# A change to a kernel

A Trainium2 kernel in Tile for eight cores. Each change is traced through the code before it is run; then its result is given, and at the end why.

## The inputs

From the reference program:

~~~python
kernel_name = 'mk_adj_preln_d1_adj_r2_890202'
_drawn_inputs = setup_float32
def setup_float32(seed: int=0):
    np.random.seed(seed)
    _w = jnp.asarray
    def _rec_inputs():
        import jax
        import jax.numpy as jnp
        _gk = jax.random.key(0)
        x = -0.0005207 + 1.001 * jax.random.normal(jax.random.fold_in(_gk, 1), (8192, 128), jnp.float32)
        _a = jax.random.bernoulli(jax.random.fold_in(_gk, 2), 0.000976562, (8192, 8192))
        _a = jnp.logical_or(_a, jnp.swapaxes(_a, -1, -2))
        _a = jnp.logical_or(_a, jnp.eye(8192, dtype=bool))
        _af = _a.astype(jnp.float32)
        _af = _af * jax.random.uniform(jax.random.fold_in(_gk, 3), (8192, 8192), jnp.float32, 0.05, 1)
        adj = _af
        return (x, adj)
    x, adj = _rec_inputs()
    def _L0_gnn_setup():
        import jax, jax.numpy as jnp
        import numpy as np
        N = 8192
        IN_DIM = 128
        OUT_DIM = 128
        def _message(X, A, W):
            deg = jnp.sum(A, axis=1, keepdims=True)
            A_norm = A / jnp.where(deg > 0, deg, 1.0)
            return A_norm @ X @ W
        key = jax.random.key(0)
        k1, k2, k3, k4 = jax.random.split(key, 4)
        X = jax.random.normal(k1, (N, IN_DIM), dtype=jnp.float32)
        A = jax.random.uniform(k2, (N, N), dtype=jnp.float32)
        W_in = jax.random.normal(k3, (IN_DIM, OUT_DIM), dtype=jnp.float32) / np.sqrt(IN_DIM)
        W_out = jax.random.normal(k4, (IN_DIM, OUT_DIM), dtype=jnp.float32) / np.sqrt(IN_DIM)
        return {'X': X, 'A': A, 'W_in': W_in, 'W_out': W_out}
    _L0_gnn_all = _L0_gnn_setup()
    _L0_gnn_in = {k: v for k, v in _L0_gnn_all.items() if k in ('W_in', 'W_out')}
    del _L0_gnn_all
    return {'x': x, 'adj': adj, 'L0_gnn_W_in': _L0_gnn_in['W_in'], 'L0_gnn_W_out': _L0_gnn_in['W_out']}
def setup_float32(seed=0):
    import zlib
    import numpy as np
    out = dict(_drawn_inputs(seed))
    spreads = {}
    factors = {}
    for name, (base, spread) in spreads.items():
        noise = np.random.default_rng([zlib.crc32(name.encode()), seed]).standard_normal(out[name].shape)
        drawn = base * np.exp(spread * noise) if base else spread * noise
        out[name] = jnp.asarray(drawn.astype(out[name].dtype))
    for name, factor in factors.items():
        out[name] = (out[name] * factor).astype(out[name].dtype)
    return out
def setup_inputs():
    return {k: jnp.asarray(v).astype(jnp.bfloat16) for k, v in setup_float32(0).items()}
~~~

## The kernel

This version passes the check below.

~~~python
import concourse.bass as bass
import concourse.tile as tile
from concourse import mybir
from concourse.masks import make_identity
from concourse.replica_groups import get_cc_xor_peer_info
from contextlib import ExitStack
FP32 = mybir.dt.float32
BF16 = mybir.dt.bfloat16
U32 = mybir.dt.uint32
ALU = mybir.AluOpType
ACTF = mybir.ActivationFunctionType
GROUPS = [list(range(8))]
EPS = 1e-5
W = 130
RING = 6
def input_shard_spec():
    return {}
def kernel(tc, ins, outs):
    nc = tc.nc
    x, adj = ins["x"], ins["adj"]
    w_in, w_out = ins["L0_gnn_W_in"], ins["L0_gnn_W_out"]
    out = outs[0]
    with ExitStack() as es:
        const = es.enter_context(tc.tile_pool(name="const", bufs=1))
        lpool = es.enter_context(tc.tile_pool(name="lpool", bufs=RING))
        tpool = es.enter_context(tc.tile_pool(name="tpool", bufs=2))
        spool = es.enter_context(tc.tile_pool(name="spool", bufs=3))
        zpool = es.enter_context(tc.tile_pool(name="zpool", bufs=2))
        ps = es.enter_context(
            tc.tile_pool(name="ps", bufs=1, space=bass.MemoryType.PSUM)
        )
        xs = const.tile([128, 4, 256], BF16, name="xs")
        xv = x[:, :].rearrange("(g k c q s) d -> c k g q (s d)", g=4, k=4, c=8, s=2)
        def load_x(eng, core, k):
            return eng.dma_start(
                out=xs[:, k, :],
                in_=xv[bass.ds(core, 1), k, :, :, :].rearrange("o g q e -> (o g) q e"),
            )
        av = adj[:, :].rearrange(
            "(a t c r s) (g k j) -> c t k g r s a j", a=4, t=4, c=8, s=2, g=4, k=4
        )
        gran = [(kp, t2) for kp in range(4) for t2 in range(4)]
        lt = {n: lpool.tile([128, 2, 4, 512], BF16, name="lt") for n in gran[0:2]}
        index = nc.sync.alloc_register("core_index")
        for arm in tc.SwitchCoreId([mybir.EngineType.SP, mybir.EngineType.Pool], n=512):
            rank = arm.logical % 8
            for k, eng in ((0, nc.sync), (1, nc.gpsimd)):
                eng.dma_start(out=xs[:, k, :], in_=xv[rank, k, :, :, :])
            for kp, t2 in gran[0:2]:
                for s in range(2):
                    for g in range(4):
                        nc.sync.dma_start(
                            out=lt[kp, t2][32 * g : 32 * g + 32, s, :, :],
                            in_=av[rank, t2, kp, g, :, s, :, :],
                        )
            nc.sync.dma_start(out=xs[:, 2, :], in_=xv[rank, 2, :, :, :])
            nc.sync.reg_mov(index, rank)
        pid = nc.sync.snap(index, min_val=0, max_val=7)
        wi = const.tile([128, 128], BF16, name="wi")
        wo = const.tile([128, 128], BF16, name="wo")
        epst = const.tile([128, 1], FP32, name="epst")
        nc.gpsimd.memset(epst[:], EPS)
        warm = const.tile([128, 1], FP32, name="warm")
        nc.scalar.activation(warm[:], epst[:], ACTF.Sqrt)
        def load(kp, t2):
            t = lpool.tile([128, 2, 4, 512], BF16, name="lt")
            lt[kp, t2] = t
            for g in range(4):
                nc.sync.dma_start(
                    out=t[32 * g : 32 * g + 32, :, :, :],
                    in_=av[bass.ds(pid, 1), t2, kp, g, :, :, :, :].rearrange(
                        "o r s a j -> (o r) s a j"
                    ),
                )
        idle = const.tile([128, 512], BF16, name="idle")
        nc.vector.memset(idle[:], 0.0)
        def keep_warm(n):
            pw = ps.tile([128, 512], FP32, name="z3")
            for _ in range(n):
                nc.tensor.matmul(
                    pw[:], lhsT=idle[:, 0:128], rhs=idle[:], start=True, stop=True
                )
        keep_warm(9)
        ident = const.tile([128, 128], BF16, name="ident")
        make_identity(nc, ident[:])
        sel = const.tile([128, 2, 4, 32], BF16, name="sel")
        for a in range(2):
            rows = slice(64 * a, 64 * a + 64)
            nc.gpsimd.tensor_copy(
                sel[rows, :, :, :],
                ident[rows, rows]
                .rearrange("p (j r) -> p j r", j=2)[:, :, None, :]
                .to_broadcast([64, 2, 4, 32]),
            )
        nc.gpsimd.dma_start(out=wi[:], in_=w_in[:, :])
        gall = const.tile([128, 4, 8, 2 * W], BF16, name="gall")
        zrecv = [const.tile([128, 8, 256], BF16, name=f"zrecv{k}") for k in range(4)]
        oall = const.tile([128, 4, 8, 256], BF16, name="oall")
        cs = [const.tile([128, 8, 2, 2], FP32, name=f"cs{n}") for n in range(3)]
        crecv = [
            const.tile([128, 8, 2, 2], FP32, name=f"crecv{n}") for n in range(3)
        ]
        cc = es.enter_context(
            tc.collective(
                replica_groups=GROUPS,
                shared_outs=[gall[:], *[z[:] for z in zrecv], oall[:], *[c[:] for c in crecv]],
                sems=15,
            )
        )
        st = const.tile([128, 8, 6], FP32, name="st")
        mv = const.tile([128, 8, 2], FP32, name="mv")
        rstd = const.tile([128, 8], FP32, name="rstd")
        hh = spool.tile([128, 2, 8, 128], BF16, name="scr")
        hn, hT = hh[:, 0, :, :], hh[:, 1, :, :]
        h4 = const.tile([128, 4, 8, 128], BF16, name="h4")
        gmine = const.tile([128, 4, 2, W], BF16, name="gmine")
        nc.gpsimd.memset(gmine[:, :, :, 128:130], 1.0)
        def stats(kp):
            for t in (2 * kp, 2 * kp + 1):
                d0 = 128 * (t % 2)
                nc.vector.bn_stats(st[:, t, :], xs[:, kp, d0 : d0 + 128])
            for t in (2 * kp, 2 * kp + 1):
                nc.vector.bn_aggr(mv[:, t, :], st[:, t, :])
        def root(t0, t1):
            return nc.scalar.activation(
                rstd[:, t0:t1], mv[:, t0:t1, 1], ACTF.Sqrt, bias=epst[:]
            )
        def recip(t0, t1):
            return nc.vector.reciprocal(rstd[:, t0:t1], rstd[:, t0:t1])
        def scale(kp, eng):
            for t in (2 * kp, 2 * kp + 1):
                d0 = 128 * (t % 2)
                last = eng.tensor_scalar(
                    hn[:, t, :],
                    xs[:, kp, d0 : d0 + 128],
                    mv[:, t, 0:1],
                    rstd[:, t : t + 1],
                    op0=ALU.subtract,
                    op1=ALU.mult,
                )
            return last
        pts, phs, pgs = {}, {}, {}
        def turn(kps, bank):
            pts[kps] = ps.tile([128, 2 * len(kps), 128], BF16, name=bank)
            for n, kp in enumerate(kps):
                for s in range(2):
                    nc.tensor.transpose(
                        pts[kps][:, 2 * n + s, :], hn[:, 2 * kp + s, :], ident[:]
                    )
        def spread(kp, banks):
            for half in range(2):
                phs[kp, half] = ps.tile([128, 2, 256], FP32, name=banks[half])
            for j in range(2):
                for half in range(2):
                    rows = slice(64 * half, 64 * half + 64)
                    nc.tensor.matmul(
                        phs[kp, half][:, j, :],
                        lhsT=sel[rows, j, :, :].rearrange("p g r -> p (g r)"),
                        rhs=hn[rows, 2 * kp : 2 * kp + 2, :].rearrange(
                            "p t d -> p (t d)"
                        ),
                        start=True,
                        stop=True,
                        tile_position=(64 * half, 0),
                    )
        def keep_columns(kps):
            nc.scalar.activation(
                hT[:, 2 * kps[0] : 2 * kps[-1] + 2, :], pts[kps][:], ACTF.Relu
            )
        def keep_rows(kp, a2, on_dve=False):
            dst = h4[:, 2 * a2 : 2 * a2 + 2, 2 * kp : 2 * kp + 2, :].rearrange(
                "p a t d -> p a (t d)"
            )
            if on_dve:
                nc.vector.tensor_scalar(dst, phs[kp, a2][:], 0.0, None, op0=ALU.max)
            else:
                return nc.scalar.activation(dst, phs[kp, a2][:], ACTF.Relu)
        def project(kps, bank):
            pgs[kps] = ps.tile([128, len(kps), 2, 128], FP32, name=bank)
            for n, kp in enumerate(kps):
                for s in range(2):
                    nc.tensor.matmul(
                        pgs[kps][:, n, s, :],
                        lhsT=hT[:, 2 * kp + s, :],
                        rhs=wi[:],
                        start=True,
                        stop=True,
                    )
        def keep_projected(kps):
            nc.scalar.copy(
                gmine[:, kps[0] : kps[-1] + 1, :, 0:128], pgs[kps][:]
            )
        def follow(later, earlier, reason):
            tc.add_manual_dep(
                later.ins,
                earlier.ins.name,
                mybir.DependencyInfo(
                    mybir.DependencyClass.Sync, mybir.DependencyReason.DATA
                ),
                reason=reason,
            )
        def send_g(kp, behind=None):
            inc = cc.remote_dma_broadcast_einops(
                gall[:, kp, :, :],
                gmine[:, kp, :, :].rearrange("p s w -> p (s w)"),
                remote_sem=cc.sems[kp],
                repeat="R p f -> S p R f",
            )
            if behind is not None:
                follow(cc.last_trigger, behind, "the first loads go ahead of the exchange")
            cc.wait_inc(cc.sems[kp], inc, acquire=[gall[:, kp, :, :]])
        zb = {}
        tt = {}
        zs = {}
        yb = [None] * 3
        junk_a = const.tile([128, 1024], BF16, name="junk_a")
        junk_v = [const.tile([128, 512], BF16, name=f"junk_v{i}") for i in range(2)]
        xo = const.tile([128, 8, 128], FP32, name="xo")
        slot_of = {0: (2, 0), 1: (2, 1), 2: (0, 0), 3: (0, 1), 4: (1, 0), 5: (1, 1), 6: (2, 2), 7: (0, 2)}
        def y_of(i):
            bank, slot = slot_of[i]
            return yb[bank][:, slot, :]
        def do_z(kp, t2, ss=(0, 1)):
            if t2 == 0 and ss[0] == 0:
                zb[kp] = [ps.tile([128, 512], FP32, name=f"z{g}") for g in range(4)]
                zs[kp] = zpool.tile([128, 8, 256], BF16, name="zs")
            for s in ss:
                for a in range(4):
                    for g in range(4):
                        nc.tensor.matmul(
                            zb[kp][g][:],
                            lhsT=h4[32 * g : 32 * g + 32, a, 2 * t2 + s, :],
                            rhs=lt[kp, t2][32 * g : 32 * g + 32, s, a, :],
                            start=(t2 == 0 and s == 0 and a == 0),
                            stop=(t2 == 3 and s == 1 and a == 3),
                            tile_position=(32 * g, 0),
                        )
        def evac_z(kp):
            for g in range(4):
                dst = zs[kp][:, :, 64 * g : 64 * g + 64]
                src = zb[kp][g][:].rearrange("p (c j) -> p c j", c=8)
                nc.scalar.copy(dst, src)
        def do_t(kp, t2, bs=(0, 4)):
            if t2 == 0:
                tt[kp] = tpool.tile([128, 8, 1024, 2], BF16, name="tt")
            src = (
                lt[kp, t2][:]
                .rearrange("p s a j -> p (s a j)")
                .bitcast(U32)
                .rearrange("p (a b c) -> p b a c", a=8, b=8)
            )
            dst = (
                tt[kp][:]
                .rearrange("p b i s -> p (b i s)")
                .bitcast(U32)
                .rearrange("p (b t a r) -> p t b a r", b=8, t=4, a=8)
            )
            for b in bs:
                done = nc.vector.transpose(dst[:, t2, b : b + 4, :, :], src[:, b : b + 4, :, :])
            return done
        halved = {}
        def sum_at(kp, b, s, h):
            n, h = (0, kp) if kp < 2 else (kp - 1, h)
            return cs[n][:, b, h, s : s + 1]
        def rows_of(kp, h):
            return (0, 1024) if kp < 2 else (512 * h, 512 * h + 512)
        def halve(kp, bs, h=0):
            i0, i1 = rows_of(kp, h)
            half = (i1 - i0) // 2
            for b in bs:
                f = spool.tile([128, 512, 2], FP32, name="scr")
                nc.gpsimd.tensor_tensor(
                    f[:, 0:half, :],
                    tt[kp][:, b, i0 : i0 + half, :],
                    tt[kp][:, b, i0 + half : i1, :],
                    op=ALU.add,
                )
                halved[kp, b, h] = f[:, 0:half, :]
        def sum_on_act(kp, bs, h=0):
            i0, i1 = rows_of(kp, h)
            for b in bs:
                src = halved.get((kp, b, h), tt[kp][:, b, i0:i1, :])
                n = src.shape[1]
                for s in range(2):
                    junk = junk_a[:, n * (s % (1024 // n)) :][:, 0:n]
                    if (kp, b, h) in halved:
                        junk = src[:, :, s]
                    nc.scalar.activation(
                        junk,
                        src[:, :, s],
                        ACTF.Copy,
                        accum_out=sum_at(kp, b, s, h),
                    )
        def sum_on_dve(kp, bs, h=0):
            i0, i1 = rows_of(kp, h)
            half = (i1 - i0) // 2
            for b in bs:
                for s in range(2):
                    last = nc.vector.scalar_tensor_tensor(
                        junk_v[s][:, 0:half],
                        tt[kp][:, b, i0 : i0 + half, s],
                        1.0,
                        tt[kp][:, b, i0 + half : i1, s],
                        op0=ALU.mult,
                        op1=ALU.add,
                        accum_out=sum_at(kp, b, s, h),
                    )
            return last
        def send_z(kp, behind=None):
            inc = cc.remote_dma_broadcast_einops(
                zrecv[kp][:],
                zs[kp][:],
                remote_sem=cc.sems[4 + kp],
                rearrange="R p S f -> S p R f",
            )
            if behind is not None:
                follow(cc.last_trigger, behind, "the last loads go ahead")
            cc.wait_inc(cc.sems[4 + kp], inc, acquire=[zrecv[kp][:]])
        def send_c(n):
            dst = crecv[n][:].rearrange("p c h s -> p c (h s)")
            inc = cc.remote_dma_broadcast_einops(
                dst,
                cs[n][:].rearrange("p c h s -> p c (h s)"),
                remote_sem=cc.sems[12 + n],
                rearrange="R p S f -> S p R f",
            )
            cc.wait_inc(cc.sems[12 + n], inc, acquire=[dst])
        def do_y(kp, t2, tiles=(0, 1)):
            if yb[0] is None:
                for i in range(3):
                    yb[i] = ps.tile([128, 3, 129], FP32, name=f"y{i}")
            for b0 in (0, 4):
                for i in [2 * t2 + n for n in tiles]:
                    for b in range(b0, b0 + 4):
                        for s in range(2):
                            nc.tensor.matmul(
                                y_of(i),
                                lhsT=tt[kp][:, b, 128 * i : 128 * i + 128, s],
                                rhs=gall[:, kp, b, s * W : s * W + 129],
                                start=(kp == 0 and b == 0 and s == 0 and slot_of[i][1] == 0),
                                stop=(kp == 3 and b == 7 and s == 1),
                                skip_group_check=True,
                            )
        def guarded_reciprocal(dst, deg, in_psum):
            if in_psum:
                for n in range(deg.shape[1]):
                    one = slice(n, n + 1)
                    nc.vector.tensor_scalar(
                        dst[:, one],
                        deg[:, one],
                        0.0,
                        deg[:, one],
                        op0=ALU.is_le,
                        op1=ALU.max,
                    )
            else:
                nc.vector.scalar_tensor_tensor(
                    dst, deg, 0.0, deg, op0=ALU.is_le, op1=ALU.max
                )
            nc.vector.reciprocal(dst, dst)
        rc = const.tile([128, 8], FP32, name="rc")
        rr = const.tile([128, 8], FP32, name="rr")
        cdeg = const.tile([128, 8], FP32, name="cdeg")
        def do_rc(n):
            if n == 0:
                some = slice(0, 4)
                nc.vector.tensor_reduce(
                    cdeg[:, some].rearrange("p (k s) -> p k s", k=2),
                    crecv[n][:].rearrange("p c k s -> p k s c"),
                    axis=mybir.AxisListType.X,
                    op=ALU.add,
                )
            else:
                some = slice(2 * n + 2, 2 * n + 4)
                nc.vector.tensor_reduce(
                    cdeg[:, some],
                    crecv[n][:].rearrange("p c h s -> p s c h"),
                    axis=mybir.AxisListType.XY,
                    op=ALU.add,
                )
            guarded_reciprocal(rc[:, some], cdeg[:, some], False)
        zsum = const.tile([128, 4, 256], BF16, name="zsum")
        partial = {}
        def reduce_z(kp, levels=(0, 1, 2)):
            zr = zrecv[kp]
            if 0 in levels:
                partial[kp] = spool.tile([128, 4, 256], FP32, name="scr")
            f4 = partial[kp]
            if 0 in levels:
                nc.gpsimd.tensor_tensor(f4[:], zr[:, 0:4, :], zr[:, 4:8, :], op=ALU.add)
            if 1 in levels:
                nc.gpsimd.tensor_tensor(
                    f4[:, 0:2, :], f4[:, 0:2, :], f4[:, 2:4, :], op=ALU.add
                )
            if 2 in levels:
                nc.gpsimd.tensor_tensor(
                    zsum[:, kp, :], f4[:, 0, :], f4[:, 1, :], op=ALU.add
                )
        def do_xo(kp):
            if kp % 2 == 0:
                pzs[kp // 2] = ps.tile([128, 4, 128], FP32, name="m")
            pz = pzs[kp // 2]
            for s in range(2):
                nc.tensor.matmul(
                    pz[:, 2 * (kp % 2) + s, :],
                    lhsT=zsum[:, kp, :].rearrange("p (m s) -> p s m", s=2)[:, s, :],
                    rhs=wo[:],
                    start=True,
                    stop=True,
                )
        pzs = {}
        def keep_xo(kp):
            for s in range(2):
                nc.vector.scalar_tensor_tensor(
                    xo[:, 2 * kp + s, :],
                    pzs[kp // 2][:, 2 * (kp % 2) + s, :],
                    rc[:, 2 * kp + s : 2 * kp + s + 1],
                    xs[:, kp, 128 * s : 128 * s + 128],
                    op0=ALU.mult,
                    op1=ALU.add,
                )
        ov = out[:, :].rearrange("(g k c q s) d -> k g q c (s d)", g=4, k=4, c=8, s=2)
        def do_rr(tiles):
            bank, slot = slot_of[tiles[0]]
            guarded_reciprocal(
                rr[:, tiles[0] : tiles[-1] + 1],
                yb[bank][:, slot : slot + len(tiles), 128],
                True,
            )
        def finish_tile(i):
            kp, s = i // 2, i % 2
            nc.vector.scalar_tensor_tensor(
                oall[:, kp, 0, 128 * s : 128 * s + 128],
                y_of(i)[:, 0:128],
                rr[:, i : i + 1],
                xo[:, i, :],
                op0=ALU.mult,
                op1=ALU.add,
            )
        def finish_tiles(kp):
            do_rr((2 * kp, 2 * kp + 1))
            finish_tile(2 * kp)
            finish_tile(2 * kp + 1)
        def finish(kp):
            for arm in tc.SwitchCoreId([mybir.EngineType.Pool], n=512):
                rank = arm.logical % 8
                if rank == 0:
                    arrivals = 0
                    for r in range(1, 8):
                        to = get_cc_xor_peer_info(
                            arm.logical + r, r, node_id_4=arm.node_id_4
                        )
                        arrivals += bin(to.peer_dma_mask).count("1")
                    cc.wait_inc(
                        cc.sems[8 + kp], arrivals, acquire=[oall[:, kp, 1:8, :]]
                    )
                else:
                    to = get_cc_xor_peer_info(
                        arm.logical, rank, node_id_4=arm.node_id_4
                    )
                    cc.remote_dma(
                        oall[:, kp, rank, :],
                        oall[:, kp, 0, :],
                        remote_sem=cc.sems[8 + kp],
                        pid=to.peer_pid,
                        routing_id=to.peer_routing_id,
                        dma_engine_mask=to.peer_dma_mask,
                    )
        def write_out():
            with tc.If(pid == 0):
                for kp in range(4):
                    for g in range(4):
                        nc.sync.dma_start(
                            out=ov[kp, g, :, :, :],
                            in_=oall[32 * g : 32 * g + 32, kp, :, :],
                        )
        es.enter_context(
            tc.manual_schedule(
                engines={
                    mybir.EngineType.PE,
                    mybir.EngineType.DVE,
                    mybir.EngineType.Activation,
                    mybir.EngineType.Pool,
                }
            )
        )
        stats(0)
        root(0, 2)
        stats(1)
        root(2, 4)
        recip(0, 2)
        scale(0, nc.vector)
        recip(2, 4)
        scale(1, nc.vector)
        spread(0, ("y0", "m"))
        keep_rows(0, 0)
        keep_rows(0, 1, True)
        turn((0,), "y1")
        keep_columns((0,))
        keep_warm(3)
        project((0,), "y2")
        keep_projected((0,))
        spread(1, ("y0", "m"))
        turn((1,), "y1")
        send_g(0, keep_rows(1, 0))
        load_x(nc.sync, pid, 3)
        for n in range(2, 16):
            load(*gran[n])
        nc.gpsimd.dma_start(out=wo[:], in_=w_out[:, :])
        keep_rows(1, 1)
        keep_columns((1,))
        do_t(0, 0)
        do_z(0, 0)
        do_t(0, 1, (0,))
        stats(2)
        root(4, 6)
        recip(4, 6)
        scale(2, nc.vector)
        do_t(0, 1, (4,))
        do_z(0, 1)
        project((1,), "y1")
        keep_projected((1,))
        stats(3)
        root(6, 8)
        recip(6, 8)
        scale(3, nc.gpsimd)
        do_y(0, 0)
        spread(2, ("y1", "m"))
        keep_rows(2, 0)
        keep_rows(2, 1)
        do_y(0, 1)
        spread(3, ("y1", "m"))
        keep_rows(3, 0)
        keep_rows(3, 1)
        send_g(1, do_t(0, 2))
        do_z(0, 2)
        turn((2, 3), "m")
        keep_columns((2, 3))
        do_y(0, 2)
        project((2, 3), "m")
        keep_projected((2, 3))
        do_t(0, 3)
        do_z(0, 3)
        halve(0, (5,))
        evac_z(0)
        send_z(0)
        halve(0, (6, 7))
        sum_on_dve(0, (0, 1, 2))
        sum_on_act(0, (3,))
        do_y(0, 3)
        sum_on_act(0, (5, 4, 6, 7))
        reduce_z(0)
        send_g(2, do_t(1, 0))
        do_t(1, 1)
        do_z(1, 0)
        do_z(1, 1)
        do_t(1, 2)
        do_z(1, 2)
        do_y(1, 0)
        send_g(3, do_t(1, 3))
        do_z(1, 3)
        halve(1, (5, 6, 7))
        evac_z(1)
        sum_on_dve(1, (0, 1, 2))
        sum_on_act(1, (3, 5, 4, 6, 7))
        do_y(1, 1)
        do_y(1, 2)
        do_y(1, 3)
        do_t(2, 0)
        do_t(2, 1)
        do_z(2, 0)
        do_z(2, 1)
        send_z(1, sum_on_dve(2, (0, 1)))
        send_c(0)
        reduce_z(1)
        sum_on_act(2, (5, 6, 7))
        do_t(2, 2)
        do_z(2, 2)
        sum_on_dve(2, (2, 3, 4))
        do_t(2, 3)
        sum_on_act(2, (7,), 1)
        do_z(2, 3)
        do_y(2, 0)
        evac_z(2)
        sum_on_dve(2, (0, 1), 1)
        sum_on_act(2, (2, 3, 4, 5, 6), 1)
        do_y(2, 1)
        do_y(2, 2)
        do_xo(0)
        do_xo(1)
        do_t(3, 0)
        send_z(2, do_t(3, 1))
        send_c(1)
        reduce_z(2)
        do_z(3, 0)
        do_z(3, 1)
        sum_on_dve(3, (0,))
        sum_on_act(3, (4, 5, 6, 7))
        do_t(3, 2)
        sum_on_dve(3, (1,))
        do_t(3, 3)
        do_z(3, 2)
        do_rc(0)
        keep_xo(0)
        keep_xo(1)
        do_rc(1)
        sum_on_dve(3, (2, 3))
        halve(3, (4, 5), 1)
        do_z(3, 3)
        evac_z(3)
        send_z(3)
        halve(3, (6,), 1)
        do_y(2, 3, (0,))
        do_y(3, 0)
        sum_on_act(3, (7, 4, 5, 6), 1)
        sum_on_dve(3, (0, 1), 1)
        finish_tiles(0)
        finish(0)
        sum_on_dve(3, (2, 3), 1)
        do_y(3, 1)
        do_xo(2)
        reduce_z(3, (0,))
        send_c(2)
        finish_tiles(1)
        reduce_z(3, (1, 2))
        finish(1)
        keep_xo(2)
        do_y(3, 2)
        finish_tiles(2)
        finish(2)
        do_y(3, 3, (0,))
        do_y(2, 3, (1,))
        do_xo(3)
        do_rc(2)
        do_rr((6,))
        keep_xo(3)
        finish_tile(6)
        do_y(3, 3, (1,))
        do_rr((7,))
        finish_tile(7)
        finish(3)
        write_out()
~~~

## The check

Each version is built for the chip and then run in the instruction-level simulator with its race detector on. The run must end, and the outputs must be finite and agree with the reference within bounds. A version can fail by a data race, a semaphore race, a deadlock, NaN or inf, wrong values, a read of memory that it has not written, or a refusal by the build. The simulator fills memory that was never written with NaN and refuses most reads of bytes that still belong to an earlier tile. Tile gives a tile its slot at its first write; tiles of one tag take their slots in the order in which the code first writes them, while other ready work may be reordered; a deadlock over slots is found when the kernel is built.

## Change 1, to the kernel above

~~~diff
--- before.py
+++ after.py
@@ -31,21 +31,18 @@
         )
         xs = const.tile([128, 4, 256], BF16, name="xs")
         xv = x[:, :].rearrange("(g k c q s) d -> c k g q (s d)", g=4, k=4, c=8, s=2)
-        def load_x(eng, core, k):
-            return eng.dma_start(
-                out=xs[:, k, :],
-                in_=xv[bass.ds(core, 1), k, :, :, :].rearrange("o g q e -> (o g) q e"),
-            )
         av = adj[:, :].rearrange(
             "(a t c r s) (g k j) -> c t k g r s a j", a=4, t=4, c=8, s=2, g=4, k=4
         )
         gran = [(kp, t2) for kp in range(4) for t2 in range(4)]
         lt = {n: lpool.tile([128, 2, 4, 512], BF16, name="lt") for n in gran[0:2]}
+        def load_x(eng, rank, k):
+            eng.dma_start(out=xs[:, k, :], in_=xv[rank, k, :, :, :])
         index = nc.sync.alloc_register("core_index")
         for arm in tc.SwitchCoreId([mybir.EngineType.SP, mybir.EngineType.Pool], n=512):
             rank = arm.logical % 8
-            for k, eng in ((0, nc.sync), (1, nc.gpsimd)):
-                eng.dma_start(out=xs[:, k, :], in_=xv[rank, k, :, :, :])
+            load_x(nc.sync, rank, 0)
+            load_x(nc.gpsimd, rank, 1)
             for kp, t2 in gran[0:2]:
                 for s in range(2):
                     for g in range(4):
@@ -53,7 +50,6 @@
                             out=lt[kp, t2][32 * g : 32 * g + 32, s, :, :],
                             in_=av[rank, t2, kp, g, :, s, :, :],
                         )
-            nc.sync.dma_start(out=xs[:, 2, :], in_=xv[rank, 2, :, :, :])
             nc.sync.reg_mov(index, rank)
         pid = nc.sync.snap(index, min_val=0, max_val=7)
         wi = const.tile([128, 128], BF16, name="wi")
@@ -93,6 +89,9 @@
                 .to_broadcast([64, 2, 4, 32]),
             )
         nc.gpsimd.dma_start(out=wi[:], in_=w_in[:, :])
+        for arm in tc.SwitchCoreId([mybir.EngineType.Pool], n=512):
+            for k in (2, 3):
+                load_x(nc.gpsimd, arm.logical % 8, k)
         gall = const.tile([128, 4, 8, 2 * W], BF16, name="gall")
         zrecv = [const.tile([128, 8, 256], BF16, name=f"zrecv{k}") for k in range(4)]
         oall = const.tile([128, 4, 8, 256], BF16, name="oall")
@@ -241,7 +240,7 @@
                 src = zb[kp][g][:].rearrange("p (c j) -> p c j", c=8)
                 nc.scalar.copy(dst, src)
         def do_t(kp, t2, bs=(0, 4)):
-            if t2 == 0:
+            if t2 == 0 and bs[0] == 0:
                 tt[kp] = tpool.tile([128, 8, 1024, 2], BF16, name="tt")
             src = (
                 lt[kp, t2][:]
@@ -503,27 +502,24 @@
         spread(1, ("y0", "m"))
         turn((1,), "y1")
         send_g(0, keep_rows(1, 0))
-        load_x(nc.sync, pid, 3)
         for n in range(2, 16):
             load(*gran[n])
         nc.gpsimd.dma_start(out=wo[:], in_=w_out[:, :])
         keep_rows(1, 1)
         keep_columns((1,))
-        do_t(0, 0)
+        do_t(0, 0, (0,))
+        stats(2)
+        stats(3)
+        root(4, 8)
+        do_t(0, 0, (4,))
+        recip(4, 8)
+        scale(2, nc.vector)
+        scale(3, nc.gpsimd)
+        do_t(0, 1)
         do_z(0, 0)
-        do_t(0, 1, (0,))
-        stats(2)
-        root(4, 6)
-        recip(4, 6)
-        scale(2, nc.vector)
-        do_t(0, 1, (4,))
         do_z(0, 1)
         project((1,), "y1")
         keep_projected((1,))
-        stats(3)
-        root(6, 8)
-        recip(6, 8)
-        scale(3, nc.gpsimd)
         do_y(0, 0)
         spread(2, ("y1", "m"))
         keep_rows(2, 0)
~~~

### Trace

1. Hunks in order.
 (a) `load_x` becomes a helper taking an integer `rank`. The first switch calls it for chunk 0 (SP) and chunk 1 (Pool).
 (b) The SP load of `xs[:, 2, :]` leaves the first switch.
 (c) A second switch, Pool only, after the `wi` load, loads chunks 2 and 3.
 (d) `do_t` creates `tt[kp]` only when `t2 == 0 and bs[0] == 0`.
 (e) The SP load of chunk 3 with `pid` goes. `do_t(0, 0)` is split in two, and `do_t(0, 1)` is joined again.
 (f) `stats(2)`, `stats(3)`, `root(4, 8)`, `recip(4, 8)`, `scale(2)` and `scale(3)` now stand before `do_z(0, 0)`.

2. Shapes of the loads. 8192 = g4·k4·c8·q·s2 gives q = 32. `xv[rank, k, :, :, :]` is [4, 32, 256], 128 rows of 256 elements, and the target `xs[:, k, :]` is [128, 256]. The removed line for chunk 2 had the same source form. The removed chunk 3 load used `bass.ds(core, 1)` and merged `o g q` to get the same rows. With k = 3 and rank 7 the indices are the last of k4 and c8, so all is in bounds. Both sides are BF16, so no cast; a plain copy from Pool is legal by either account of the Trainium skill's DMA page.

3. Who writes each chunk of `xs` before its first read? Chunk 0: SP, first switch, then `stats(0)`. Chunk 1: Pool, first switch, then `stats(1)`. Chunks 2 and 3: each arm of the second switch, `for k in (2, 3)`, then `stats(2)` and `stats(3)`. The second switch precedes all of these in the code, so the reads are recorded as depending on the writes. The chunks are disjoint 256-element columns, so the four loads do not overlap. Every arm issues the same two DMAs, so the completion count is the same whichever arm a core takes. Does any name go missing? The old `load_x(nc.sync, pid, 3)` was the only late caller and is removed; `load` still uses `pid`, which is still snapped from `index`.

4. Is the second switch legal where it stands? It names only Pool, and its DMAs are issued by `nc.gpsimd`, so no other engine needs a branch. `finish` already uses `tc.SwitchCoreId([mybir.EngineType.Pool], n=512)`, and the first switch already issues a Pool DMA inside an arm; the new block combines these two forms. It holds no register or collective. On Pool, the `wi` load before it and the `gmine` memset after do not touch `xs`.

5. Can Pool be held up so that chunk 2 never comes? Before the switch Pool runs the chunk 1 load, the `epst` memset, `make_identity`, the `sel` copies (which need `ident` only) and the `wi` DMA. None waits on a peer core. `send_g(0)`, Pool work that can depend on peers, is later in the code and inside the manual schedule. So chunks 2 and 3 likely do not wait for the exchange.

6. `do_t` and its tile. Call `do_t(0, 0, (0,))`: t2 = 0, bs[0] = 0, `tt[0]` is created and b 0..3 written. Call `do_t(0, 0, (4,))`: the condition is false, so the same tile receives b 4..7. Under the old condition this second call would have made another tile; the new test closes that. `do_t(0, 1)` writes b 0..3 and 4..7 at t = 1. For kp = 1, 2, 3 the default `bs=(0, 4)` has bs[0] = 0, so each creates its tile once. With two `tpool` slots, `tt[2]` still waits for `tt[0]`'s last reader, `do_y(0, 3)` or a sum, all earlier in the code.

7. First readers of `tt[0]`: `do_y(0, 0)` reads tiles 0 and 1, i 0..255, for all b 0..7. That range is t = 0, written by the two halves of step 6, both ahead in the code.

8. Statistics. `stats(2)` fills mv 4 and 5, `stats(3)` fills mv 6 and 7. `root(4, 8)` reads `mv[:, 4:8, 1]`, [128, 4], and writes `rstd[:, 4:8]`, [128, 4], with the [128, 1] bias `epst`. `recip(4, 8)` is in place over the same four columns. `scale(2, nc.vector)` uses columns 4, 5 and `scale(3, nc.gpsimd)` columns 6, 7. All four mv columns have been written before the root. The DVE-to-ACT-to-DVE hand-off and the DVE-to-Pool hand-off are tracked reads, so semaphores are placed. `scale(3)` on Pool reads and writes SBUF only; the PSUM ban does not bite.

9. Does the new order close a cycle? DVE: first half of `do_t(0, 0)` (needs `lt[0, 0]`), stats, second half, `recip(4, 8)` (needs ACT), `scale(2)`, `do_t(0, 1)`. ACT: `keep_rows(1, 1)`, `keep_columns((1,))`, `root(4, 8)`, `keep_projected((1,))`. The root needs only DVE stats. `keep_rows(1, 1)` and `keep_columns((1,))` need `spread(1)` and `turn((1,))`, on PE before any `do_z`. PE: `do_z(0, 0)`, `do_z(0, 1)`, `project((1,))`, `do_y(0, 0)`, the same PE order as before. Pool: `send_g(0)`, `wo`, `scale(3)`, then `send_g(1, do_t(0, 2))`. Each peer's send follows its own `keep_rows(1, 0)`, which depends on nothing moved. Nothing points backwards.

10. Slots of `lt`. Six slots: n = 0..5 load freely, n = 6 waits for `lt[0, 0]`, read by both halves of `do_t(0, 0)` and by `do_z(0, 0)`. None of these needs n = 6 or later. Even a `do_z(0, 0)` behind in time waits only for `h4` tokens 0 and 1 and the z banks, whose `z3` predecessor from `keep_warm(3)` is earlier on PE.

11. PSUM and `scr`. The tags y0, y1, y2, m are first written in the old sequence: `project((1,), "y1")`, bank 2 by `do_y(0, 0)`, `spread(2, ("y1", "m"))`. Bank y1's accumulator is first written at tile 4, in `do_y(0, 2)`, after `project((2, 3), "m")`'s predecessors on y1 are read. `hh` keeps its `scr` slot until `project((2, 3))`, ahead of the fourth `scr` user. `scale(2)` and `scale(3)` write `hn` 4..7, which `spread(2)`, `spread(3)` and `turn((2, 3))` read later.

12. Weighing: the riskiest new access is the Pool-switch load of `xs[:, 2:4]` read by `stats(2)` and `stats(3)`; it is closed by the same code order and tracking as chunk 1. The next riskiest, the split transpose, is closed by `bs[0] == 0`. A residual doubt concerns the builder's handling of the extra Pool switch. The forecast is a pass.

Verdict before the run: it passes the check (chance of passing: 88 in 100).

### Result

The version passed the check.

## Why change 1 passed

A near version read memory that it had not written, or went out of bounds:

~~~text
concourse.bass_interp.WorkerFailure: Worker process crashed during simulation: 1 (exit code 1), 2 (exit code 1), 3 (exit code 1), 4 (exit code 1), 5 (exit code 1), 6 (exit code 1), 7 (exit code 1), 8 (exit code 1)
Worker 1 raised RuntimeError: Attempt to read data for sbuf tensor tt_11062 (id: 57) accessed memory that's partially uninitialized
(The other workers' errors are in this exception's `raised`, and on stderr.)
~~~

From that version to this one:

~~~diff
--- before.py
+++ after.py
@@ -241,5 +241,5 @@
                 nc.scalar.copy(dst, src)
         def do_t(kp, t2, bs=(0, 4)):
-            if t2 == 0:
+            if t2 == 0 and bs[0] == 0:
                 tt[kp] = tpool.tile([128, 8, 1024, 2], BF16, name="tt")
             src = (
~~~

The place most easily broken is the split transpose. The code now calls `do_t(0, 0, (0,))` and then `do_t(0, 0, (4,))`, both with `t2` = 0. Under the old test `if t2 == 0:` each call would run `tt[kp] = tpool.tile(...)`, and the second would rebind `tt[0]` to a fresh tile. That tile would get b 4 to 7 at t = 0 and all eight b at t = 1 to 3, while b 0 to 3 at t = 0 would remain in the abandoned tile.

`do_y(0, 0)` reads `tt[kp][:, b, 128 * i : 128 * i + 128, s]` for tiles 0 and 1, which is i 0 to 255, the t = 0 range, for every b. The near version differs only in that test, and its message reports a read of a `tt` tensor that is "partially uninitialized". It does not name the reader.

With `if t2 == 0 and bs[0] == 0:` the second call has `bs[0]` = 4 and writes into the same tile. Other chunks use the default `(0, 4)`, so each still gets one tile. The deciding rule comes from the code: each `tpool.tile()` call makes a new tile, and rebinding the name carries no bytes over.

The moved loads hold because every Pool arm writes chunks 2 and 3 of `xs` before `stats(2)` and `stats(3)` in the code.

On a chip. No chip run of this version is shown, and a pass in the simulator leaves that open.

The trace in hindsight. The forecast was right. Step 6 decided it, and step 7 supplies a reader that the other condition would have broken.

Step 2, "merged `o g q`": the removed rearrange `"o g q e -> (o g) q e"` merged only o and g, which gives the same [4, 32, 256] source as the new form.

Step 9, "needs only DVE stats": the root also reads `epst[:]` as bias, written by an early Pool memset.

Step 10, "waits only for `h4` tokens 0 and 1 and the z banks": `do_z(0, 0)` also reads `lt[0, 0]`, so it waits for that load.

Step 11, "after `project((2, 3), "m")`'s predecessors on y1 are read": that project uses tag m and stands after `do_y(0, 2)`. The earlier y1 tiles are those of `turn((0,), "y1")`, `turn((1,), "y1")`, `project((1,), "y1")` and `spread(2)` and `spread(3)`.

The pass settles step 12's doubt about the extra Pool switch, for the build and simulator.

To carry over. When one call of a helper that allocates a tile is split in two, check that only the first part allocates; otherwise the later part rebinds the name and readers meet bytes written only in the abandoned tile.
